# A change to a kernel

A Trainium2 kernel in raw Bass. Each change is traced through the code before it is run; then its result is given, and at the end why.

## The inputs

From the reference program:

~~~python
kernel_name = 'mk_xattn_ffn_d1_seqx_r2_1de055'
~~~

The reference program's inputs, by name, type and shape:

~~~text
x: float32 [2, 1024, 2048]
pos_BxS: int32 [2, 1024]
ctx_1024: float32 [2, 2048, 512]
L0_xattn_attn_read_w: float32 [512, 3, 4]
L0_xattn_attn_read_g: float32 [1536]
L0_xattn_attn_read_b: float32 [1536]
L0_xattn_qkv_w: float32 [3, 512, 512]
L0_xattn_attn_wod_w: float32 [520, 512]
L0_xattn_attn_wab_w: float32 [112, 512]
L0_xattn_attn_wab_b: float32 [112]
L0_xattn_attn_du_w: float32 [512, 8]
L0_xattn_attn_du_b: float32 [512]
L0_xattn_mlp_read_w: float32 [512, 2, 4]
L0_xattn_mlp_read_g: float32 [1024]
L0_xattn_mlp_read_b: float32 [1024]
L0_xattn_mlp_wod_w: float32 [520, 2048]
L0_xattn_mlp_wab_w: float32 [112, 2048]
L0_xattn_mlp_wab_b: float32 [112]
L0_xattn_mlp_du_w: float32 [512, 8]
L0_xattn_mlp_du_b: float32 [512]
L0_ffn_weight_q: int32 [2048, 2048]
L0_ffn_scale: float32 [2048, 32]
L0_ffn_zp: float32 [2048, 32]
L0_ffn_bias: float32 [2048]
~~~

## The kernel

This version passes the check below. Parts that the changes do not touch are left out, as marked.

~~~python
import math
from contextlib import ExitStack
import numpy as np
import concourse.bass as bass
from concourse import mybir
F32 = mybir.dt.float32
F32R = mybir.dt.float32r
I32 = mybir.dt.int32
BF16 = mybir.dt.bfloat16
ALU = mybir.AluOpType
ACT = mybir.ActivationFunctionType
AX = mybir.AxisListType.X
ds = bass.ds
P = 128
B, L, D = 2, 1024, 2048
T = B * L
H, C = 512, 4
RH = 16
HS = H // RH
DR = 8
NH, HD = 16, 32
M = 2048
NA = (C - 1) * RH
NAB = NA + C * RH
NW = H + DR + NAB
G = 64
EPS = 1e-5
TILES = T // P
KD, KH, KM = D // P, H // P, M // P
QT = L // P
HEADS = B * NH
CH = 4
# ... lines 33 to 38 stand in the diff
        self.reg, self.off, self.tiles = reg, off, tiles
    def __sub__(self, n):
        return Step(self.reg, self.off - n, self.tiles)
    def exists(self):
        return self.reg is not None or self.off >= 0
    def at(self, per=1, extra=0):
        if self.reg is None:
            return per * self.off + extra
        return self.reg * per + (self.off * per + extra)
    def turn(self, ring, per, extra=0):
        if self.reg is None:
            return per * (self.off // ring) + extra
        return self.reg * (per // ring) + (self.off // ring * per + extra)
def steps(eng, tiles, depth, unroll, body, peel=0, start=0, after=None):
    head = -(-max(depth, peel) // unroll) * unroll
    turns = (tiles - head) // unroll
    for s in range(start, head):
        body(Step(None, s, tiles), s % unroll, lambda d, s=s: 0 <= s - d < tiles)
    if turns:
        with eng.Fori(0, turns) as i:
            base = i * unroll
            for j in range(unroll):
                body(Step(base, head + j, tiles), j, lambda d: True)
    for s in range(head + turns * unroll, tiles + depth):
        body(Step(None, s, tiles), s % unroll, lambda d, s=s: 0 <= s - d < tiles)
        if after is not None and s >= tiles:
            after(s - tiles)
def count(tile, per, event):
    if tile.reg is None and tile.off >= tile.tiles:
        return per * tile.tiles
    assert per * tile.off + event > 0
    return tile.at(per, event)
# ... lines 71 to 75 left out
TAKEN = []
def allocators(nc, ctx, tag=""):
    def sb(name, shape, dt=F32):
        return ctx.enter_context(nc.sbuf_tensor(tag + name, shape, dt))
    def ps(name, shape, dt=F32):
        return ctx.enter_context(nc.psum_tensor(tag + name, shape, dt))
    def sem(name):
        handle = nc.alloc_semaphore(name=tag + name)
        TAKEN.append(handle)
        return handle
    return sb, ps, sem
def shelf(nc, tag, start, end):
    at = start
    def put(name, shape, dt=F32):
        nonlocal at
        handle = nc.alloc_sbuf_tensor_at(tag + name, shape, dt, offset=at)
        at += -(-4 * math.prod(shape[1:]) // 32) * 32
        assert at <= end, (tag, name, at, end)
        return handle
    return put
# ... lines 96 to 98 left out
def spread(ap, *dims):
    return ap.broadcast_to(list(dims))
def build_constants(nc, ctx, io):
    sb, ps, sem = allocators(nc, ctx, "c_")
    k = {}
    k["ident"] = sb("ident", [P, P])
# ... lines 105 to 108 left out
        sb2, _, sem = allocators(nc, c, "c_")
# ... lines 110 to 134 left out
def build_qkv(nc, io, k, zone):
    HD2 = HD // 2
    with ExitStack() as ctx:
        _, _, sem = allocators(nc, ctx, "s1_")
        O = 3
        OW = O * HD
        sb = shelf(nc, "s1_", zone["keep"], zone["tables"])
# ... lines 142 to 144 left out
        sb = shelf(nc, "s1_", zone["tables"] + 4 * zone["slot"], zone["end"])
# ... lines 146 to 155 left out
        sb = shelf(nc, "s1_", zone["small"], zone["keep"])
# ... lines 157 to 163 left out
        inv = sb("q_inv", [P, HD2])
# ... lines 165 to 167 left out
        w_in, small_in, blk, dve_w, act_w, pe_w, d = (sem(n) for n in
# ... lines 169 to 275 left out
        sb = shelf(nc, "s1_", zone["tables"], zone["tables"] + 4 * zone["slot"])
# ... lines 277 to 295 left out
        sb = shelf(nc, "s1_", zone["raw"], zone["end"])
# ... lines 297 to 595 left out
        return dict(sync=sync, tensor=tensor, scalar=scalar, gpsimd=gpsimd, vector=vector, rows_read=rows_read, stored=stored,
                    state_stored=state_stored, projected=projected, reads_out=reads_out, banks_out=banks_out,
                    outputs_out=outputs_out, values_made=values_made, added=added)
def build_attention(nc, io, k, zone, qkv):
    with ExitStack() as ctx:
        _, _, sem = allocators(nc, ctx, "s2_")
# ... lines 602 to 615 left out
        sb = shelf(nc, "s2_", zone["tables"], zone["end"])
# ... lines 617 to 622 left out
        sb = shelf(nc, "s2_", zone["small"], zone["keep"])
# ... lines 624 to 643 left out
        av_mm, o_ok = sem("av_mm"), sem("o_ok")
        o_out = [sem(f"o_out{i}") for i in range(2)]
        LAST = 4
# ... lines 647 to 655 left out
        def sync_ahead(sp, i):
# ... lines 657 to 687 left out
        def tensor(pe):
            def scores(s, p, g):
# ... lines 690 to 700 left out
                for qi, off in rows[g]:
                    at, kk = off, 0
                    while kk < (qi + 1) * P:
                        n = min((qi + 1) * P - kk, 512 - at % 512)
                        last = kk + n == (qi + 1) * P
# ... lines 706 to 778 left out
        def vector_ahead(dve, i):
            if i == 1:
                for g in range(SG - 1):
                    maxima(dve, Step(None, 0, HEADS), 0, g)
# ... lines 783 to 882 left out
        def outputs_out(pe):
            pe.wait_ge(o_ok, 2 * HEADS)
        return dict(sync_ahead=sync_ahead, sync=sync, vector_ahead=vector_ahead, tensor=tensor, scalar=scalar, gpsimd_ahead=gpsimd_ahead, gpsimd=gpsimd, vector=vector, stored=stored, values_read=values_read,
                    tables_read=tables_read, scores_out=scores_out, outputs_out=outputs_out)
def build_write1(nc, io, k, zone, qkv, att):
    HW = H // 2
    S0 = DR + 1
# ... lines 890 to 893 left out
    with ExitStack() as ctx:
        _, _, sem = allocators(nc, ctx, "s3_")
        sb = shelf(nc, "s3_", zone["keep"], zone["tables"])
        wh = sb("w_wh", [P, KH, NW], F32R)
# ... lines 898 to 918 stand in the diff
        m32 = sb("w_m32", [P, HD])
        flat64 = sb("w_flat", [P, P])
        wraw0 = shelf(nc, "s3_", zone["raw"] + 20 * 1024, zone["end"])("w_raw0", [P, 2, NW])
        wraw1 = shelf(nc, "s3_", zone["raw"] + 8 * 1024, zone["end"])("w_raw1", [P, 2, NW])
        braw = shelf(nc, "s3_", zone["raw"] + 13 * 1024 + 256, zone["end"])("w_braw", [P, NW])
        sb = shelf(nc, "s3_", zone["XB"], zone["XA"])
# ... lines 925 to 927 left out
        sb = shelf(nc, "s3_", zone["E"], zone["end"])
# ... lines 929 to 931 left out
        yn = sb("w_yn", [P, 2, H])
# ... lines 933 to 939 stand in the diff
        psA, psB, psD, psX, psT0, psT1, psR = banks(
# ... lines 941 to 951 stand in the diff
            if i == 2:
                qkv["projected"](sp)
                qkv["added"](sp, TILES)
                sp.sem_inc(k["settled"], 1)
# ... lines 956 to 973 stand in the diff
            dve.tensor_reduce(m32[:], k["ident"][:].rearrange("p (c j) -> p j c", c=C), AX, ALU.max)\
# ... lines 975 to 980 stand in the diff
            pool.memset(spf[:, 0:HD], 0.0).then_inc(ready, 1)
            pool.wait_ge(prep, 2)
            pool.sem_inc(k["settled"], 1)
            pool.wait_ge(rw_in, 16)
            pool.tensor_tensor(spf[:, HD:].rearrange("p (t j) -> p t j", j=HD),
                               spread(rw[:].rearrange("p t o -> p (t o)").unsqueeze(2), P, KD * 2, HD),
                               spread(m32[:].unsqueeze(1), P, KD * 2, HD), ALU.mult).then_inc(ready, 1)
            for part, raw in enumerate((wraw0, wraw1)):
                pool.wait_ge(w_hi, part + 1)
                pool.tensor_tensor(wl[:, 2 * part:2 * part + 2], raw[:], wh[:, 2 * part:2 * part + 2], ALU.subtract)\
                    .then_inc(w_lo, 1)
            pool.wait_ge(w_hi, 3)
# ... lines 993 to 999 stand in the diff
            return io[name][b * HEADS // B:(b + 1) * HEADS // B].rearrange(folded, j=width)
        def load_sums(sp, b):
            att["stored"](sp, (b + 1) * HEADS // B)
# ... lines 1003 to 1006 left out
        def store_inverse(sp, b):
            sp.wait_ge(rec_ok, b + 1)
# ... lines 1009 to 1015 stand in the diff
        ab_mm, pa_ok = sem("ab_mm"), sem("pa_ok")
        dl_mm, dl_ok, d_mm = sem("dl_mm"), sem("dl_ok"), sem("d_mm")
        low_e, relu_ok, sg_ok, den_ok, inv_ok, gate_ok = (sem(n) for n in
            ("low_e", "relu_ok", "sg_ok", "den_ok", "inv_ok", "gate_ok"))
        g_ok, t_ok = sem("g_ok"), sem("t_ok")
        sp_e, delta_ok, ab_ok, bar_ok = sem("sp_e"), sem("delta_ok"), sem("ab_ok"), sem("bar_ok")
        prod_ok, res_ok = sem("prod_ok"), sem("res_ok")
        t_mm, t_ev, r_mm = sem("t_mm"), sem("t_ev"), sem("r_mm")
        n_e, ln_e, yn_ok = sem("n_e"), sem("ln_e"), sem("yn_ok")
        g_mm, g_ev = sem("g_mm"), sem("g_ev")
        st_out = [sem(f"st_out{p}") for p in range(2)]
        t_out = [sem(f"t_out{p}") for p in range(2)]
# ... lines 1028 to 1039 left out
        LAST = 4
# ... lines 1041 to 1049 left out
        def load_state(sp, s, q):
            if (s - 3).exists():
                sp.wait_ge(t_ok, count(s - 3, C, C))
            sp.sem_inc(k["settled"], 1)
            if (s - 3).exists():
                sp.wait_ge(res_ok, count(s - 3, C, SKIP))
            sp.sem_inc(k["settled"], 1)
            sp.dma_start(hin[:, q], io["hsD"][ds((s - 1).at(P), P), :]).then_inc(h_in[q], 16)
        def sync_ahead(sp, i):
# ... lines 1059 to 1062 left out
            if i == 2:
                att["values_read"](sp)
                load_outputs(sp, Step(None, 0, TILES), 0)
                load_inverse(sp, 0)
                att["tables_read"](sp)
# ... lines 1068 to 1075 stand in the diff
                if s.reg is None and s.off == 2:
                    load_sums(sp, 1)
                if s.reg is None and s.off == 3:
                    store_inverse(sp, 1)
                if s.reg is None and s.off == 4:
# ... lines 1081 to 1085 left out
                if live(3):
                    sp.wait_ge(res_ok, count(s - 3, C, C))
                    sp.sem_inc(k["settled"], 1)
                    sp.dma_start(io["hs2"][ds((s - 3).at(P), P), :], res[:, q]).then_inc(st_out[q], 16)
# ... lines 1090 to 1097 left out
        def tensor(pe, after):
# ... lines 1099 to 1116 left out
            def product(s, side, live):
# ... lines 1118 to 1120 left out
                elif live(3):
                    pe.wait_ge(t_ev, count(s - 3, 4, 3))
                elif (s - 2).exists():
                    pe.wait_ge(pa_ok, count(s - 2, 2, 2))
# ... lines 1125 to 1127 left out
                for kt in range(KH):
                    for a, b in ((yh, wh), (yh, wl), (yl, wh)):
                        mm = pe.matmul(bank[:, 0:n], a[:, kt], b[:, kt, cols], start=False,
                                       stop=(kt == KH - 1 and a is yl))
                mm.then_inc(ab_mm, 1)
# ... lines 1133 to 1149 stand in the diff
                    pe.wait_ge(dl_ok, count(s - 1, 1, 1))
                if live(3):
                    pe.wait_ge(t_ev, count(s - 3, 4, (4, 2)[o]))
# ... lines 1153 to 1156 left out
                mm.then_inc(g_mm, 1)
            def deltas(s):
                pe.wait_ge(dl_ok, count(s - 1, 1, 1))
                if (s - 2).exists():
                    pe.wait_ge(res_ok, count(s - 2, C, FIRST + 1))
                pe.matmul(psD[:], dlT[:], du[:], start=True, stop=True).then_inc(d_mm, 1)
            def read(s):
                pe.wait_ge(t_ev, count(s - 3, 4, 4))
# ... lines 1165 to 1171 left out
                                       spf[:, HD + kt * 2 * HD - lead:HD + (kt + 1) * 2 * HD],
                                       start=True, stop=True)
# ... lines 1174 to 1187 stand in the diff
                    turn(s, q, 2)
                if live(1):
                    product(s, 0, live)
                if live(3):
# ... lines 1192 to 1201 stand in the diff
                if live(1):
# ... lines 1203 to 1208 stand in the diff
                act.wait_ge(ab_ok, count(s - 2, 1, 1))
                if c == 0:
                    if (s - 3).exists():
                        act.wait_ge(res_ok, count(s - 3, C, C))
                else:
                    act.wait_ge(res_ok, count(s - 2, C, SKIP if c == 1 else FIRST))
                act.activation((psX, psD, psX)[c][:], ab[:, c], ACT.Exp, scale=-1.0).then_inc(bar_ok, 1)
            def evacuate(s, j):
                act.wait_ge(t_mm, count(s - 3, 4, j + 1))
                if j == 0 and (s - 4).exists():
                    act.wait_ge(r_mm, count(s - 4, 1, 1))
                bank = (psT[0], psT[1], psB, psT[0])[j]
                act.activation(hT[:, 4 * j:4 * j + 4].rearrange("p t j -> p (t j)"), bank[:], ACT.Copy)\
                   .then_inc(t_ev, 1)
# ... lines 1223 to 1304 left out
        def gpsimd(pool, after):
# ... lines 1306 to 1327 left out
            def gains(s, q):
# ... lines 1329 to 1342 left out
                pool.tensor_tensor(slots(g[:, q]), spread(outs.unsqueeze(1), P, C - 1, HS, RH),
                                   rows16(gate[:, 4], C - 1), ALU.mult).then_inc(g_ok, 1)
            def body(s, p, live):
# ... lines 1346 to 1349 left out
                if live(0):
# ... lines 1351 to 1353 left out
                    pool.tensor_tensor(yraw[:], ypart[:, p, 0], ypart[:, p, 1], ALU.add).then_inc(o_ok, 1)
# ... lines 1355 to 1358 left out
                    gains(s, q)
# ... lines 1360 to 1365 stand in the diff
                    dve.wait_ge(ln_e, count(s - 5, 2, 1))
# ... lines 1367 to 1375 left out
            def normalise(s):
                view = psR[:].rearrange("p b (t o j) -> p b t o j", o=2, j=HD)
                dve.wait_ge(ln_e, count(s - 4, 2, 2))
                for o in range(2):
                    if (s - 5).exists():
                        dve.wait_ge(g_mm, count(s - 5, 2, o + 1))
# ... lines 1382 to 1397 left out
            def deltas(s):
# ... lines 1399 to 1405 left out
                dve.tensor_tensor(slots(ab[:]), spread(delta.unsqueeze(1), P, C - 1, HS, RH),
                                  rows16(gate[:, 0], C - 1), ALU.mult).then_inc(ab_ok, 1)
            def skip(s, q):
                dve.wait_ge(ab_ok, count(s - 1, 1, 1))
                dve.wait_ge(t_ok, count(s - 1, C, SKIP))
                dve.tensor_tensor(psD[:], psD[:], t[:, C - 1], ALU.mult).then_inc(prod_ok, 1)
# ... lines 1412 to 1416 left out
                dve.tensor_tensor(block_plane(res[:, q], C - 1), psD[:].rearrange("p (t j) -> p t j", j=HD),
                                  plane(hin[:, q], C - 1).rearrange("p (t j) -> p t j", j=HD), ALU.add)\
                   .then_inc(res_ok, 1)
            def body(s, p, live):
# ... lines 1421 to 1428 stand in the diff
                    update(s, p, 1)
                if live(0):
                    dve.wait_ge(o_mm, count(s, 1, 1))
                    dve.wait_ge(o_ok, count(s, 1, 1))
                    dve.tensor_tensor(psA[:], psA[:], yraw[:], ALU.mult).then_inc(o_norm, 1)
# ... lines 1434 to 1437 left out
                if live(0):
                    dve.wait_ge(y_hi, count(s, 1, 1))
                    dve.tensor_tensor(yl[:].rearrange("p t j -> p (t j)"), psA[:], yh[:].rearrange("p t j -> p (t j)"),
                                      ALU.subtract).then_inc(y_lo, 1)
                if live(1):
                    deltas(s)
                    skip(s, q)
# ... lines 1445 to 1451 stand in the diff
    HW = H // 2
    S0 = DR + 1
    PA, PB = DR + NA + HW, HW + NA + RH
    A0, O0 = S0, S0 + NA
    B0 = O0 + H
    K0 = B0 + NA
    with ExitStack() as ctx:
        _, _, sem = allocators(nc, ctx, "s5_")
# ... lines 1460 to 1466 stand in the diff
        one_c = sb("w_one", [P, 1])
        eps_c = sb("w_eps", [P, 1])
        sb = shelf(nc, "s5_", zone["W"], zone["XB"])
# ... lines 1470 to 1472 left out
        hT = sb("w_hT", [P, KD, P])
        g = sb("w_g", [P, C - 1, H])
# ... lines 1475 to 1481 stand in the diff
        hin = sb("w_hin", [P, 2, D])
        res = sb("w_res", [P, 2, D])
        sb = shelf(nc, "s5_", zone["S"], zone["W"])
# ... lines 1485 to 1488 left out
        sb = shelf(nc, "s5_", zone["S"], zone["S"] + 2 * zone["slot"])
        wraw = sb("w_raw", [P, RW, PT, NW])
# ... lines 1491 to 1493 left out
            ("w_psT0", [P, 512]), ("w_psT1", [P, 512]))
# ... lines 1495 to 1500 stand in the diff
        ab_mm, pa_ok = sem("ab_mm"), sem("pa_ok")
        dl_mm, dl_ok, d_mm = sem("dl_mm"), sem("dl_ok"), sem("d_mm")
        sp_e, relu_ok, sg_ok, den_ok, inv_ok, gate_ok = sem("sp_e"), sem("relu_ok"), sem("sg_ok"), sem("den_ok"), sem("inv_ok"), sem("gate_ok")
        g_ok, t_ok = sem("g_ok"), sem("t_ok")
        delta_ok, ab_ok, bar_ok = sem("delta_ok"), sem("ab_ok"), sem("bar_ok")
        prod_ok, sub_ok, res_ok = sem("prod_ok"), sem("sub_ok"), sem("res_ok")
        st_e, ln_e, xn_ok = sem("st_e"), sem("ln_e"), sem("xn_ok")
        t_mm, t_ev = sem("t_mm"), sem("t_ev")
        st_out = [sem(f"st_out{p}") for p in range(2)]
        t_out = sem("t_out")
        def planes(ap, blocks=False):
            return ap.rearrange("p (t c j) -> p c t j" if blocks else "p (c t j) -> p c t j", c=C, j=HD)
        def cells(ap):
# ... lines 1514 to 1520 left out
        LAST = 5
        def sync_ahead(sp, i):
            if i == 0:
                sp.wait_ge(cleared, 1)
                sp.wait_ge(mlp["x_lo"], 2 * TILES)
                sp.wait_ge(mlp["w_lo"], KM)
# ... lines 1527 to 1533 stand in the diff
        def scalar_ahead(act, i):
# ... lines 1535 to 1541 left out
            act.activation(wh[:, i * PT:(i + 1) * PT], wraw[:, i % RW], ACT.Copy).then_inc(w_hi, 1)
        def vector_ahead(dve, i):
            if i == 0:
                dve.wait_ge(mlp["mm_u"], 7 * KS)
                dve.wait_ge(stored["w_out"], 16 * stored["groups"])
# ... lines 1547 to 1562 stand in the diff
        def load_y(sp, s):
            if (s - 1).exists():
# ... lines 1565 to 1568 left out
            sp.dma_start(yraw[:].rearrange("p t j -> p (t j)"),
                         io["mlpT"][ds(s.at(), 1)].rearrange("o p f -> (o p) f")).then_inc(y_in, 16)
        def sync(sp, after):
            sp.wait_ge(mlp["mm_u"], CHUNKS * KM)
            sp.wait_ge(mlp["mo_ok"], CHUNKS * KM)
            def body(s, p, live):
                if live(2):
# ... lines 1576 to 1578 left out
                    sp.dma_start(hin[:, p], io["hs2"][ds((s - 2).at(P), P), :]).then_inc(h_in[p], 16)
                if live(0):
                    load_y(sp, s)
                if live(4):
                    sp.wait_ge(res_ok, count(s - 4, 1, 1))
                    sp.sem_inc(k["settled"], 1)
                if live(3):
                    sp.dma_start(xin[:], io["xP"][ds((s - 3).at(P), P), :]).then_inc(xin_in, 16)
                if live(4):
                    sp.dma_start(io["x3"][ds((s - 4).at(P), P), :], res[:, p]).then_inc(st_out[p], 16)
                if live(5):
                    sp.wait_ge(t_ev, count(s - 5, 4, 4))
                    sp.sem_inc(k["settled"], 1)
                    sp.dma_start(io["xnT"][ds((s - 5).at(), 1)].rearrange("o p f -> (o p) f"),
                                 hT[:].rearrange("p t j -> p (t j)")).then_inc(t_out, 16)
            steps(sp, TILES, LAST + 1, 2, body, LAST + 2, start=1, after=after)
        def drained(sp):
            sp.wait_ge(t_out, 16 * TILES)
# ... lines 1597 to 1603 stand in the diff
                n = cols.stop - cols.start
                if kt == 0:
                    pe.matmul(bank[:, 0:n], c64[:], brow[:, cols], start=True, stop=False)
                for a, b in ((yh, wh), (yh, wl), (yl, wh)):
                    mm = pe.matmul(bank[:, 0:n], a[:, p, kt], b[:, kt, cols], start=False,
                                   stop=(kt == KM - 1 and a is yl))
# ... lines 1610 to 1620 stand in the diff
                    pe.wait_ge(t_ev, count(s - 5, 4, 4))
                pe.matmul(psT[1][:], dlT[:], du[:], start=True, stop=True).then_inc(d_mm, 1)
            def turn(s, live, j):
                if j == 0:
                    pe.wait_ge(xn_ok, count(s - 4, 1, 1))
                    if live(2):
                        pe.wait_ge(dl_ok, count(s - 2, 1, 1))
# ... lines 1628 to 1630 left out
                else:
                    pe.wait_ge(t_ev, count(s - 4, 4, j - 1))
# ... lines 1633 to 1681 left out
        def scalar(act, after, amid, between, early):
# ... lines 1683 to 1703 left out
            def normalise(s, p):
# ... lines 1705 to 1711 left out
                act.activation(st[:, 5:6], st[:, 3:4], ACT.Copy, scale=st[:, 4:5]).then_inc(ln_e, 1)
# ... lines 1713 to 1716 left out
            def evacuate(s, j):
                act.wait_ge(t_mm, count(s - 4, 4, j + 1))
                if j == 0 and (s - 5).exists():
                    act.wait_ge(t_out, dma_count(s - 5, 1, 1))
                act.activation(hT[:, 4 * j:4 * j + 4].rearrange("p t j -> p (t j)"), psT[j % 2][:], ACT.Copy)\
                   .then_inc(t_ev, 1)
            def body(s, p, live):
# ... lines 1724 to 1726 left out
                    hi_y(act, s, p, 0)
                if live(2):
# ... lines 1729 to 1735 stand in the diff
                        early()
                if live(0):
# ... lines 1738 to 1754 left out
        def gpsimd(pool, after):
# ... lines 1756 to 1775 left out
            def gains(s, p):
# ... lines 1777 to 1780 left out
                pool.tensor_tensor(slots(g[:]), spread(outs.unsqueeze(1), P, C - 1, HS, RH),
                                   rows16(gate[:, 3], C - 1), ALU.mult).then_inc(g_ok, 1)
                if (s - 3).exists():
                    pool.wait_ge(prod_ok, count(s - 3, 1, 1))
                pool.tensor_tensor(t[:, C - 1].rearrange("p (s r) -> p s r", r=RH), outs,
                                   spread(pa[:, p, K0:].unsqueeze(1), P, HS, RH), ALU.mult).then_inc(g_ok, 1)
                pool.wait_ge(g_ok, count(s - 2, 2, 2))
                pool.wait_ge(h_in[p], dma_count(s - 2, 2, 1))
                pool.tensor_tensor(cells(t[:, 0:C - 1]), planes(hin[:, p], blocks=True)[:, 0:C - 1], cells(g[:]),
                                   ALU.subtract).then_inc(t_ok, 1)
# ... lines 1791 to 1796 left out
                    gains(s, p)
            steps(pool, TILES, LAST, 2, body, LAST + 1, after=after)
# ... lines 1799 to 1804 stand in the diff
                dve.tensor_tensor(flat(psAB[:]), flat(psAB[:]), flat(t[:]), ALU.mult).then_inc(prod_ok, 1)
                dve.wait_ge(prod_ok, count(s - 3, 1, 1))
# ... lines 1807 to 1817 left out
                dve.tensor_tensor(res[:, q], flat(psAB[:]), xin[:], ALU.add).then_inc(res_ok, 1)
            def statistics(s, q):
                dve.wait_ge(res_ok, count(s - 3, 1, 1))
# ... lines 1821 to 1827 left out
            def gates(s, p):
                if (s - 3).exists():
                    dve.wait_ge(res_ok, count(s - 3, 1, 1))
# ... lines 1831 to 1836 left out
                delta = psAB[:, C - 1].rearrange("p (s r) -> p s r", r=RH)
# ... lines 1838 to 1843 stand in the diff
                    if not live(1):
# ... lines 1845 to 1848 left out
                elif live(3):
# ... lines 1850 to 1856 stand in the diff
                    hi_y=lambda act, half: hi_y(act, first, 0, half),
                    ab_mm=ab_mm, pa_ok=pa_ok, y_lo=y_lo, t_out=t_out, st_out=st_out, res_ok=res_ok, t_ev=t_ev, drained=drained)
def build_mlp(nc, io, k, zone, w1, plane):
    UNITS = CHUNKS * KM
    WIDE = UNITS - 12
    with ExitStack() as ctx:
        _, _, sem = allocators(nc, ctx, "s4_")
        sb = shelf(nc, "s4_", zone["S"], zone["W"])
# ... lines 1865 to 1869 left out
        sb = shelf(nc, "s4_", zone["W"], zone["XB"])
# ... lines 1871 to 1885 left out
        asked, split = (0, 1, 3, 4), (2, 3, 5, 6)
# ... lines 1887 to 1907 left out
            sp.wait_ge(w1["t_out"][tile % 2], 16 * (tile // 2 + 1))
# ... lines 1909 to 1932 left out
        def sync_ahead(sp, i):
# ... lines 1934 to 2059 left out
        return dict(sync=sync, tensor=tensor, scalar=scalar, vector=vector, sync_ahead=sync_ahead, tensor_ahead=tensor_ahead,
                    scalar_ahead=scalar_ahead, gpsimd_ahead=gpsimd_ahead, mm_u=mm_u, mo_ok=mo_ok, x_lo=x_lo, w_lo=w_lo, spare_out=mo_out[2:], spare=WIDE // 4)
def build_plane(nc, io, k, zone):
    GR = P // (G // C)
    RING = 3
    with ExitStack() as ctx:
        _, _, sem = allocators(nc, ctx, "s7_")
        sb = shelf(nc, "s7_", zone["E"], zone["end"])
# ... lines 2068 to 2075 left out
        def second(i):
# ... lines 2077 to 2110 left out
        return dict(load=load, less_zero=less_zero, times_scale=times_scale, difference=difference, store=store,
                    w_out=w_out, d_out=d_out, groups=C * KH)
def build_ffn(nc, io, k, zone, w2):
    PAIRS = TILES // 2
    HK = KD // 2
# ... lines 2116 to 2167 left out
    with ExitStack() as ctx:
        _, _, sem = allocators(nc, ctx, "s6_")
        W, XA, XB, S, slot = zone["W"], zone["XA"], zone["XB"], zone["S"], zone["slot"]
        sb = shelf(nc, "s6_", W, W + 5 * slot)
# ... lines 2172 to 2179 left out
        sb = shelf(nc, "s6_", start, XA + 7616 + 80896)
# ... lines 2181 to 2186 left out
        sb = shelf(nc, "s6_", XB, XA)
        pool_of += [sb(f"f_acc{n}", [P, H]) for n in range(12, 28)]
        sb = shelf(nc, "s6_", S, W)
# ... lines 2190 to 2192 left out
        sb = shelf(nc, "s6_", W + 6 * slot, W + 7 * slot)
# ... lines 2194 to 2270 left out
        def sync_ahead(sp, i):
# ... lines 2272 to 2401 left out
        def lo_x(dve, u):
            dve.wait_ge(x_hi, u + 1)
            dve.tensor_tensor(xl[u % 4][:], whole_x(u), xh[u % 3][:], ALU.subtract).then_inc(x_lo, 1)
        def lo_piece(dve, n):
            q, kt = n // HK, n % HK
            dve.wait_ge(w_hi, n + 1)
            dve.tensor_tensor(low(q, kt), whole_w(n), high(q, kt), ALU.subtract).then_inc(w_lo, 1)
        def finish(dve, u):
            dve.wait_ge(mm_ok, u + 1)
            for (half, n, sign), cell in zip(product(u)[3], touched(u)):
# ... lines 2412 to 2415 left out
                elif cell not in late or u > late[cell]:
# ... lines 2417 to 2427 stand in the diff
                lo_x(dve, 3)
                finish(dve, 1)
            if i == 1:
                lo_x(dve, 6)
            if i == 2:
                finish(dve, 5)
                lo_x(dve, 7)
                for n in range(HK + 4, 2 * HK):
                    lo_piece(dve, n)
                finish(dve, 6)
        def vector_amid(dve, i):
# ... lines 2439 to 2526 left out
        return dict(sync=sync, tensor=tensor, scalar=scalar, gpsimd=gpsimd, vector=vector, sync_ahead=sync_ahead,
                    tensor_ahead=tensor_ahead, scalar_ahead=scalar_ahead, vector_ahead=vector_ahead, gpsimd_ahead=gpsimd_ahead,
                    tensor_amid=tensor_amid, scalar_amid=scalar_amid, scalar_between=scalar_between, scalar_early=scalar_early, vector_amid=vector_amid)
def build_rest(nc, io, k, zone):
    held = len(TAKEN)
# ... lines 2532 to 2538 stand in the diff
    for handle in spent:
        nc.release_semaphore(handle)
    held = len(TAKEN)
    w2 = build_write2(nc, io, k, zone, mlp, plane, cleared)
    ffn = build_ffn(nc, io, k, zone, w2)
    renewed = TAKEN[held:]
    with nc.Block() as block:
# ... lines 2546 to 2577 left out
        def _(pool):
# ... lines 2579 to 2584 left out
            for handle in renewed:
                pool.sem_clear(handle)
            pool.sem_inc(cleared, 1)
# ... lines 2588 to 2590 left out
        def _(dve):
            def ahead(i):
                if i == 1:
                    w1["prepare_vector"](dve)
                att["vector_ahead"](dve, i)
            qkv["vector"](dve, ahead)
# ... lines 2597 to 2603 stand in the diff
    slot, half = 8 * 1024, 32 * 1024
    zone = {"slot": slot, "half": half, "S": base, "W": base + 3 * slot}
    zone["XB"] = zone["W"] + KS * slot
    zone["XA"] = zone["XB"] + half
    zone["E"] = zone["XA"] + half
# ... lines 2609 to 2619 left out
        io[name] = nc.dram_tensor(name, shape, F32).ap()
# ... lines 2621 to 2623 left out
        zone = lay_out(nc)
# ... lines 2625 to 2676 left out
    io = {n: nc.dram_tensor(n, v.shape, mybir.dt.from_np(v.dtype), kind="ExternalInput").ap() for n, v in arrays.items()}
# ... lines 2678 to 2681 left out
~~~

## The check

Each version is built for the chip and then run in the instruction-level simulator with its race detector on. The run must end, and the outputs must be finite and agree with the reference within bounds. A version can fail by a data race, a semaphore race, a deadlock, NaN or inf, wrong values, a read of memory that it has not written, or a refusal by the build. The simulator fills memory that was never written with NaN and refuses most reads of bytes that still belong to an earlier tile. The race detector takes semaphore waits and drains, with what follows from them, as order. Queue order serves between TensorE's matmuls and transposes, except in the row-tile case below; on another engine it does not order a compute instruction's write after an earlier compute instruction's read, whatever the distance. It also counts as data races, when nothing orders them, two engines on one PSUM bank and 32-partition quadrant, reads included; two matmuls from different row tiles of one tiling mode into one bank and quadrant; and two Pool instructions in which different Q7 cores both read or both write the same 16 partitions, the cores being counted from each operand's start partition. A wait on an engine's compute instruction covers its earlier compute instructions. Most reads of SBUF or PSUM bytes last written under another tensor's name are refused, padding included.

## Change 1, to the kernel above

~~~diff
--- before.py
+++ after.py
@@ -33,6 +33,7 @@
 CHUNKS = TILES // CH
 KS = KM // 2
 NEG = -1e30
+LOW = 32
 EXP_LN_SET = 6
 class Step:
     def __init__(self, reg, off, tiles):
@@ -898,21 +899,24 @@
         wl = sb("w_wl", [P, KH, NW], F32R)
         brow = sb("w_brow", [P, NW], F32R)
         c64 = sb("w_c64", [P, P], F32R)
-        du = sb("w_du", [S0, H])
+        du = sb("w_du", [3 * LOW, H], F32R)
         spf = sb("w_spf", [P, KD * 2 * HD + HD])
-        pick = sb("w_pick", [NH, KH, P])
+        pick = sb("w_pick", [2 * NH, KH, P], F32R)
         pa = sb("w_pa", [P, 2, 1 + NW])
         one_c = sb("w_one", [P, 1])
         eps_c = sb("w_eps", [P, 1])
         gam = sb("w_gam", [P, 2 * KH])
         bet = sb("w_bet", [P, 2 * KH])
+        second = sb("w_second", [P, 1])
+        duraw = nc.alloc_sbuf_tensor_at("s3_w_duraw", [3 * LOW, H], F32, offset=zone["keep"] + 2 * KH * NW * 4 + NW * 4 + P * 4)
         sb = shelf(nc, "s3_", zone["tables"], zone["XB"])
         yraw = sb("w_y", [P, KH * P])
         yh = sb("w_yh", [P, KH, P], F32R)
         yl = sb("w_yl", [P, KH, P], F32R)
-        sb = shelf(nc, "s3_", zone["S"], zone["S"] + 4 * zone["slot"] // 2)
+        sb = shelf(nc, "s3_", zone["S"], zone["S"] + 3 * zone["slot"])
         ypart = sb("w_yp", [P, 2, 2, KH * P])
-        rr = sb("w_rr", [NH, B, L])
+        rr = sb("w_rr", [2 * NH, B, L])
+        rs = sb("w_rs", [2 * NH, B, L], F32R)
         sb = shelf(nc, "s3_", zone["small"] + zone["slot"] // 4 * 3, zone["keep"])
         sums = sb("w_sums", [P, B, HEADS // B * L // P])
         rw = sb("w_rw", [P, KD, 2])
@@ -933,7 +937,8 @@
         gT = sb("w_gT", [P, 2, 2, KH * P])
         sp_ = sb("w_sp", [P, H + NA])
         gate = sb("w_gate", [P, 5, NA])
-        dlT = sb("w_dlT", [S0, P])
+        dlT = sb("w_dlT", [3 * LOW, P], F32R)
+        zd = sb("w_zd", [P, 3 * LOW])
         nst = sb("w_nst", [P, 2, 6])
         nmv = sb("w_nmv", [P, 2, 2])
         nsc = sb("w_nsc", [P, 2, 2])
@@ -941,11 +946,13 @@
             nc, "s3_", ("w_psA", [P, 512]), ("w_psB", [P, 512]), ("w_psD", [P, 512]), ("w_psX", [P, 512]),
             ("w_psT0", [P, 512]), ("w_psT1", [P, 512]), ("w_psR", [P, 2, 512]))
         psT = [psT0, psT1]
-        psL = psT[1][0:S0, 0:P]
+        psL = psT[1][0:3 * LOW, 0:P]
         w_in = [sem(f"w_in{i}") for i in range(2)]
         rw_in, small_in = sem("rw_in"), sem("small_in")
         sums_in, rec_ok, rec_out, rr_in = sem("sums_in"), sem("rec_ok"), sem("rec_out"), sem("rr_in")
         w_hi, prep, w_lo, ready = sem("w_hi"), sem("prep"), sem("w_lo"), sem("ready")
+        du_zero, du_in, du_ok, pick_ok, rs_ok, z_zero, z_ok = (sem(n) for n in
+            ("du_zero", "du_in", "du_ok", "pick_ok", "rs_ok", "z_zero", "z_ok"))
         def prepare_sync(sp, i):
             if i == 0:
                 sp.dma_start(wraw0[:], io["wo1"][:, 0:2]).then_inc(w_in[0], 16)
@@ -956,18 +963,18 @@
                 sp.dma_start(wraw1[:], io["wo1"][:, 2:4]).then_inc(w_in[1], 16)
                 sp.dma_start(rw[:], io["wr2"]).then_inc(rw_in, 16)
                 sp.dma_start(braw[:], io["bsm1"]).then_inc(small_in, 16)
-                sp.dma_start(du[:], io["du1"]).then_inc(small_in, 16)
                 sp.dma_start(gam[:], io["g2"]).then_inc(small_in, 16)
                 sp.dma_start(bet[:], io["b2"]).then_inc(small_in, 16)
+                sp.wait_ge(du_zero, 1)
+                for j in range(3):
+                    sp.dma_start(duraw[j * LOW:j * LOW + S0], io["du1"]).then_inc(du_in, 16)
         def prepare_scalar(act):
             act.wait_ge(prep, 2)
             act.activation(c64[:], flat64[:], ACT.Copy).then_inc(ready, 1)
-            act.activation(pick[:].rearrange("h g (n d) -> h (g n) d", d=HD),
-                           spread(k["ident"][0:NH, 0:NH].unsqueeze(2), NH, NH, HD), ACT.Copy).then_inc(ready, 1)
             for part, raw in enumerate((wraw0, wraw1)):
                 act.wait_ge(w_in[part], 16)
                 act.activation(wh[:, 2 * part:2 * part + 2], raw[:], ACT.Copy).then_inc(w_hi, 1)
-            act.wait_ge(small_in, 64)
+            act.wait_ge(small_in, 48)
             act.activation(brow[:], braw[:], ACT.Copy).then_inc(w_hi, 1)
         def prepare_vector(dve):
             dve.memset(flat64[:], 1.0 / 64).then_inc(prep, 1)
@@ -975,6 +982,7 @@
                .then_inc(prep, 1)
         def prepare_gpsimd(pool):
             qkv["projected"](pool)
+            pool.memset(duraw[:], 0.0).then_inc(du_zero, 1)
             pool.memset(one_c[:], 1.0).then_inc(ready, 1)
             pool.memset(eps_c[:], EPS).then_inc(ready, 1)
             pool.memset(pa[:, :, 0:1], 1.0).then_inc(ready, 1)
@@ -993,7 +1001,7 @@
             pool.sem_inc(k["settled"], 1)
             pool.wait_ge(w_lo, 2)
             pool.tensor_tensor(brow[64:P, :], braw[64:P, :], brow[64:P, :], ALU.subtract).then_inc(ready, 1)
-            pool.wait_ge(ready, 8)
+            pool.wait_ge(ready, 7)
         folded = "n (q j) -> (n q) j"
         width = HEADS // B * L // P
         def half_of(name, b):
@@ -1009,7 +1017,27 @@
             sp.dma_start(half_of("oR", b), sums[:, b]).then_inc(rec_out, 16)
         def load_inverse(sp, b):
             sp.wait_ge(rec_out, 16 * (b + 1))
-            sp.dma_start(rr[:, b], io["oR"][b * NH:(b + 1) * NH]).then_inc(rr_in, 16)
+            for j in range(2):
+                sp.dma_start(rr[j * NH:(j + 1) * NH, b], io["oR"][b * NH:(b + 1) * NH]).then_inc(rr_in, 16)
+        def split_inverse(dve, b):
+            dve.wait_ge(rr_in, 32 * (b + 1))
+            dve.tensor_copy(rs[:, b], rr[:, b]).then_inc(rs_ok, 1)
+            dve.wait_ge(rs_ok, 2 * b + 1)
+            dve.scalar_tensor_tensor(rs[:, b], rr[:, b], second[0:2 * NH, :], rs[:, b], ALU.mult, ALU.subtract).then_inc(rs_ok, 1)
+        def prepare_tables(dve):
+            ident = k["ident"]
+            dve.wait_ge(ready, 7)
+            dve.tensor_tensor(pick[:].rearrange("h g (n d) -> h (g n) d", d=HD),
+                              spread(ident[0:2 * NH, NH:2 * NH].unsqueeze(2), 2 * NH, NH, HD),
+                              spread(ident[0:2 * NH, 0:NH].unsqueeze(2), 2 * NH, NH, HD), ALU.subtract).then_inc(pick_ok, 1)
+            dve.tensor_reduce(second[0:2 * NH, :], ident[0:2 * NH, NH:2 * NH], AX, ALU.max).then_inc(pick_ok, 1)
+            rounded = pa[2 * LOW:, 1, 2 * LOW:2 * LOW + H][0:LOW].bitcast(F32R)
+            dve.wait_ge(du_in, 48)
+            dve.tensor_copy(rounded, duraw[2 * LOW:3 * LOW]).then_inc(du_ok, 1)
+            dve.tensor_copy(du[0:2 * LOW], duraw[0:2 * LOW]).then_inc(du_ok, 1)
+            dve.wait_ge(du_ok, 2)
+            dve.tensor_tensor(du[2 * LOW:3 * LOW], duraw[2 * LOW:3 * LOW], rounded.bitcast(F32), ALU.subtract).then_inc(du_ok, 1)
+            dve.wait_ge(pick_ok, 2)
         o_in = [sem(f"o_in{p}") for p in range(2)]
         o_ok, o_mm, o_norm, y_hi, y_lo = sem("o_ok"), sem("o_mm"), sem("o_norm"), sem("y_hi"), sem("y_lo")
         h_in = [sem(f"h_in{p}") for p in range(2)]
@@ -1068,8 +1096,12 @@
                 load_state(sp, Step(None, 1, TILES), 0)
                 load_outputs(sp, Step(None, 1, TILES), 1)
         def vector_ahead(dve, i):
+            if i == 0:
+                prepare_tables(dve)
             if i == 1:
                 invert_sums(dve, 0)
+            if i == 3:
+                split_inverse(dve, 0)
         def sync(sp, after):
             def body(s, p, live):
                 q = 1 - p
@@ -1133,17 +1165,17 @@
             def spread_sums(s):
                 if (s - 1).exists():
                     pe.wait_ge(pa_ok, count(s - 1, 2, 1))
-                inv = rr[:].rearrange("h b t -> h (b t)")[:, ds(s.at(P), P)]
+                inv = rs[:].rearrange("h b t -> h (b t)")[:, ds(s.at(P), P)]
                 for c in range(KH):
                     mm = pe.matmul(psA[:, c * P:(c + 1) * P], pick[:, c], inv, start=True, stop=True)
                 mm.then_inc(o_mm, 1)
             def turn_small(s, q, live):
-                pe.wait_ge(pa_ok, count(s - 1, 2, 1))
+                pe.wait_ge(z_ok, count(s - 1, 2, 2))
                 if live(3):
                     pe.wait_ge(t_ev, count(s - 3, 4, 2))
                 elif (s - 2).exists():
                     pe.wait_ge(dl_ok, count(s - 2, 1, 1))
-                pe.transpose(psL, pa[:, q, 0:S0], k["ident"][:]).then_inc(dl_mm, 1)
+                pe.transpose(psL, zd[:], k["ident"][:]).then_inc(dl_mm, 1)
             def turn_read(s, o, live):
                 pe.wait_ge(yn_ok, count(s - 4, 2, o + 1))
                 if o == 1 and live(1):
@@ -1174,14 +1206,14 @@
                 mm.then_inc(r_mm, 1)
             att["scores_out"](pe)
             pe.wait_ge(w_lo, 2)
-            pe.wait_ge(ready, 8)
-            pe.wait_ge(rr_in, 16)
+            pe.wait_ge(ready, 7)
+            pe.wait_ge(pick_ok, 2)
+            pe.wait_ge(du_ok, 3)
+            pe.wait_ge(rs_ok, 2)
             def body(s, p, live):
                 q = 1 - p
                 if s.reg is None and s.off == 3:
                     att["outputs_out"](pe)
-                if s.reg is None and s.off == 5:
-                    pe.wait_ge(rr_in, 32)
                 if live(3):
                     turn(s, q, 0)
                     turn(s, q, 1)
@@ -1192,10 +1224,10 @@
                     turn(s, q, 3)
                 if live(1):
                     product(s, 1, live)
+                if live(0):
+                    spread_sums(s)
                 if live(1):
                     turn_small(s, q, live)
-                if live(0):
-                    spread_sums(s)
                 if live(4):
                     turn_read(s, 0, live)
                     turn_read(s, 1, live)
@@ -1203,6 +1235,8 @@
                     deltas(s)
                 if live(3):
                     read(s)
+                if s.reg is None and s.off == 5:
+                    pe.wait_ge(rs_ok, 4)
             steps(pe, TILES, LAST, 2, body, LAST + 2, after=after)
         def scalar(act, after):
             def bar(s, c):
@@ -1360,6 +1394,17 @@
             steps(pool, TILES, LAST, 2, body, LAST + 2, after=after)
         def vector(dve):
             att["outputs_out"](dve)
+            dve.memset(zd[:], 0.0).then_inc(z_zero, 1)
+            dve.wait_ge(z_zero, 1)
+            dve.wait_ge(ready, 7)
+            def split_low(s, q):
+                dve.wait_ge(pa_ok, count(s - 1, 2, 1))
+                if (s - 2).exists():
+                    dve.wait_ge(dl_mm, count(s - 2, 1, 1))
+                cells = zd[:].rearrange("p (g j) -> p g j", j=LOW)
+                dve.tensor_copy(cells[:, 0:3:2, 0:S0].bitcast(F32R), spread(pa[:, q, 0:S0].unsqueeze(1), P, 2, S0)).then_inc(z_ok, 1)
+                dve.wait_ge(z_ok, count(s - 1, 2, 1))
+                dve.tensor_tensor(cells[:, 1, 0:S0].bitcast(F32R), pa[:, q, 0:S0], cells[:, 0, 0:S0], ALU.subtract).then_inc(z_ok, 1)
             def statistics(s):
                 dve.wait_ge(r_mm, count(s - 4, 1, 1))
                 if (s - 5).exists():
@@ -1421,8 +1466,12 @@
                 q = 1 - p
                 if live(4):
                     statistics(s)
+                if s.reg is None and s.off == 5:
+                    split_inverse(dve, 1)
                 if live(2):
                     update(s, p, 0)
+                if live(1):
+                    split_low(s, q)
                 if live(4):
                     normalise(s)
                 if live(2):
@@ -1445,7 +1494,7 @@
                 if s.reg is None and s.off == 2:
                     invert_sums(dve, 1)
             steps(dve, TILES, LAST, 2, body, LAST + 2)
-        return dict(sync_ahead=sync_ahead, vector_ahead=vector_ahead, prepare_sync=prepare_sync, prepare_scalar=prepare_scalar,
+        return dict(kept=[o_ok, o_mm, r_mm, g_mm, g_ok, t_ok, res_ok, t_ev] + t_out, sync_ahead=sync_ahead, vector_ahead=vector_ahead, prepare_sync=prepare_sync, prepare_scalar=prepare_scalar,
                     prepare_vector=prepare_vector, prepare_gpsimd=prepare_gpsimd, sync=sync, tensor=tensor, scalar=scalar, gpsimd=gpsimd, vector=vector, o_ok=o_ok, o_mm=o_mm,
                     r_mm=r_mm, g_mm=g_mm, g_ok=g_ok, t_ok=t_ok, res_ok=res_ok, t_ev=t_ev, t_out=t_out)
 def build_write2(nc, io, k, zone, mlp, stored, cleared):
@@ -1460,7 +1509,8 @@
         sb = shelf(nc, "s5_", zone["XA"], zone["end"])
         brow = sb("w_brow", [P, NW], F32R)
         c64 = sb("w_c64", [P, P], F32R)
-        du = sb("w_du", [S0, H])
+        du = sb("w_du", [3 * LOW, H], F32R)
+        duraw = nc.alloc_sbuf_tensor_at("s5_w_duraw", [3 * LOW, H], F32, offset=zone["XA"] + NW * 4 + P * 4)
         braw = sb("w_braw", [P, NW])
         wl = sb("w_wl", [P, KM, NW], F32R)
         wh = sb("w_wh", [P, KM, NW], F32R)
@@ -1475,7 +1525,8 @@
         pa = sb("w_pa", [P, 2, 1 + NW])
         sp_ = sb("w_sp", [P, H + NA])
         gate = sb("w_gate", [P, 4, NA])
-        dlT = sb("w_dlT", [S0, P])
+        dlT = sb("w_dlT", [3 * LOW, P], F32R)
+        zd = sb("w_zd", [P, 3 * LOW])
         nst = sb("w_nst", [P, 4, 6])
         st = sb("w_st", [P, 6])
         sb = shelf(nc, "s5_", zone["XB"], zone["XA"])
@@ -1495,6 +1546,7 @@
         psT = [psT0, psT1]
         w_in = [sem(f"w_in{i}") for i in range(RW)]
         small_in, w_hi, w_lo, prep, one_ok = (sem(n) for n in ("small_in", "w_hi", "w_lo", "prep", "one_ok"))
+        du_zero, du_in, z_zero, z_ok = sem("du_zero"), sem("du_in"), sem("z_zero"), sem("z_ok")
         y_in, y_hi, y_lo = sem("y_in"), sem("y_hi"), sem("y_lo")
         h_in = [sem(f"h_in{p}") for p in range(2)]
         xin_in = sem("xin_in")
@@ -1527,7 +1579,9 @@
             if i == RW - 1:
                 sp.wait_ge(mlp["mm_u"], 7 * KS)
                 sp.dma_start(braw[:], io["bsm2"]).then_inc(small_in, 16)
-                sp.dma_start(du[:], io["du2"]).then_inc(small_in, 16)
+                sp.wait_ge(du_zero, 1)
+                for j in range(3):
+                    sp.dma_start(duraw[j * LOW:j * LOW + S0], io["du2"]).then_inc(du_in, 16)
             if i >= RW:
                 sp.wait_ge(w_lo, i + 1 - RW)
             sp.dma_start(wraw[:, i % RW], io["wo2"][:, i * PT:(i + 1) * PT]).then_inc(w_in[i % RW], 16)
@@ -1547,16 +1601,25 @@
                 dve.wait_ge(stored["d_out"], 16 * stored["groups"] // 2)
                 for out in mlp["spare_out"]:
                     dve.wait_ge(out, 16 * mlp["spare"])
+                dve.wait_ge(cleared, 1)
+                dve.memset(duraw[:], 0.0).then_inc(du_zero, 1)
             if i == RW:
                 dve.memset(one_c[:], 1.0).then_inc(one_ok, 1)
                 dve.memset(eps_c[:], EPS).then_inc(one_ok, 1)
                 dve.memset(psT[0][:, 0:P], 1.0 / 64).then_inc(prep, 1)
                 dve.wait_ge(prep, 1)
                 dve.tensor_copy(c64[:], psT[0][:, 0:P]).then_inc(prep, 1)
-                dve.wait_ge(small_in, 32)
+                dve.wait_ge(small_in, 16)
                 dve.tensor_copy(brow[:], braw[:]).then_inc(prep, 1)
                 dve.wait_ge(prep, 3)
                 dve.tensor_tensor(brow[64:P, :], braw[64:P, :], brow[64:P, :], ALU.subtract).then_inc(prep, 1)
+                dve.wait_ge(prep, 4)
+                rounded = braw[2 * LOW:3 * LOW, 0:H].bitcast(F32R)
+                dve.wait_ge(du_in, 48)
+                dve.tensor_copy(rounded, duraw[2 * LOW:3 * LOW]).then_inc(prep, 1)
+                dve.tensor_copy(du[0:2 * LOW], duraw[0:2 * LOW]).then_inc(prep, 1)
+                dve.wait_ge(prep, 6)
+                dve.tensor_tensor(du[2 * LOW:3 * LOW], duraw[2 * LOW:3 * LOW], rounded.bitcast(F32), ALU.subtract).then_inc(prep, 1)
             dve.wait_ge(w_hi, i + 1)
             part = slice(i * PT, (i + 1) * PT)
             dve.tensor_tensor(wl[:, part], wraw[:, i % RW], wh[:, part], ALU.subtract).then_inc(w_lo, 1)
@@ -1597,7 +1660,7 @@
             for out in st_out:
                 sp.wait_ge(out, 16 * TILES // len(st_out))
         def tensor(pe, after, amid):
-            pe.wait_ge(prep, 4)
+            pe.wait_ge(prep, 7)
             pe.wait_ge(w_lo, parts)
             def multiply(p, kt, side):
                 bank, cols = (psA, slice(0, PA)) if side == 0 else (psB, slice(PA, NW))
@@ -1610,11 +1673,10 @@
                 if kt == KM - 1:
                     mm.then_inc(ab_mm, 1)
             def turn_small(s):
-                pe.wait_ge(pa_ok, count(s - 2, 2, 1))
-                pe.wait_ge(one_ok, 3)
+                pe.wait_ge(z_ok, count(s - 2, 2, 2))
                 if (s - 5).exists():
                     pe.wait_ge(t_ev, count(s - 5, 4, 3))
-                pe.transpose(psT[0][0:S0, 0:P], pa[:, s.off % 2, 0:S0], k["ident"][:]).then_inc(dl_mm, 1)
+                pe.transpose(psT[0][0:3 * LOW, 0:P], zd[:], k["ident"][:]).then_inc(dl_mm, 1)
             def deltas(s):
                 pe.wait_ge(dl_ok, count(s - 2, 1, 1))
                 if (s - 5).exists():
@@ -1729,7 +1791,7 @@
                     act.wait_ge(dl_mm, count(s - 2, 1, 1))
                     if (s - 3).exists():
                         act.wait_ge(d_mm, count(s - 3, 1, 1))
-                    act.activation(dlT[:], psT[0][0:S0, 0:P], ACT.Copy).then_inc(dl_ok, 1)
+                    act.activation(dlT[:], psT[0][0:3 * LOW, 0:P], ACT.Copy).then_inc(dl_ok, 1)
                     if not live(1):
                         amid()
                     elif not live(0):
@@ -1799,6 +1861,17 @@
         def vector(dve, after, amid):
             dve.wait_ge(mlp["mm_u"], CHUNKS * KM)
             dve.memset(pa[:, :, 0:1], 1.0).then_inc(one_ok, 1)
+            dve.memset(zd[:], 0.0).then_inc(z_zero, 1)
+            dve.wait_ge(z_zero, 1)
+            dve.wait_ge(one_ok, 3)
+            def split_low(s, p):
+                dve.wait_ge(pa_ok, count(s - 2, 2, 1))
+                if (s - 3).exists():
+                    dve.wait_ge(dl_mm, count(s - 3, 1, 1))
+                cells = zd[:].rearrange("p (g j) -> p g j", j=LOW)
+                dve.tensor_copy(cells[:, 0:3:2, 0:S0].bitcast(F32R), spread(pa[:, p, 0:S0].unsqueeze(1), P, 2, S0)).then_inc(z_ok, 1)
+                dve.wait_ge(z_ok, count(s - 2, 2, 1))
+                dve.tensor_tensor(cells[:, 1, 0:S0].bitcast(F32R), pa[:, p, 0:S0], cells[:, 0, 0:S0], ALU.subtract).then_inc(z_ok, 1)
             def update(s, q):
                 dve.wait_ge(bar_ok, count(s - 3, 1, 1))
                 dve.wait_ge(t_ok, count(s - 3, 1, 1))
@@ -1838,6 +1911,8 @@
                 dve.tensor_tensor(slots(psAB[:, 0:C - 1]), spread(delta.unsqueeze(1), P, C - 1, HS, RH),
                                   rows16(gate[:, 0], C - 1), ALU.mult).then_inc(ab_ok, 1)
             def body(s, p, live):
+                if live(2) and live(1):
+                    split_low(s, p)
                 if live(3):
                     update(s, 1 - p)
                 if live(2):
@@ -1850,7 +1925,8 @@
                     amid(2)
                 if live(3):
                     statistics(s, 1 - p)
-            steps(dve, TILES, LAST, 2, body, LAST + 1, after=after)
+            last = Step(None, TILES + 1, TILES)
+            steps(dve, TILES, LAST, 2, body, LAST + 1, after=lambda i: after(i, lambda: split_low(last, 1)))
         first = Step(None, 0, TILES)
         return dict(sync=sync, tensor=tensor, scalar=scalar, gpsimd=gpsimd, vector=vector, sync_ahead=sync_ahead,
                     scalar_ahead=scalar_ahead, vector_ahead=vector_ahead, load_y=lambda sp: load_y(sp, first),
@@ -2417,11 +2493,14 @@
                     dve.wait_ge(b_ok, bias_of[cell] + 1)
                 last_add[cell] = u
                 dve.tensor_tensor(acc(cell)[:], acc(cell)[:], psF[u % 2][:], ALU.add if sign > 0 else ALU.subtract).then_inc(y_ok, 1)
-        def vector_ahead(dve, i):
+        def vector_ahead(dve, i, split):
             if i == 0:
                 lo_x(dve, 0)
                 lo_x(dve, 1)
-                for n in range(HK):
+                lo_piece(dve, 0)
+                lo_piece(dve, 1)
+                split()
+                for n in range(2, HK):
                     lo_piece(dve, n)
                 lo_x(dve, 2)
                 finish(dve, 0)
@@ -2532,7 +2611,9 @@
     qkv = build_qkv(nc, io, k, zone)
     att = build_attention(nc, io, k, zone, qkv)
     spent = TAKEN[held:]
+    first = len(TAKEN)
     w1 = build_write1(nc, io, k, zone, qkv, att)
+    spent += [handle for handle in TAKEN[first:] if not any(handle is kept for kept in w1["kept"])]
     plane = build_plane(nc, io, k, zone)
     mlp = build_mlp(nc, io, k, zone, w1, plane)
     cleared = nc.alloc_semaphore(name="cleared")
@@ -2597,7 +2678,7 @@
             att["vector"](dve, lambda i: w1["vector_ahead"](dve, i))
             w1["vector"](dve)
             mlp["vector"](dve, w2["vector_ahead"])
-            w2["vector"](dve, lambda i: ffn["vector_ahead"](dve, i), lambda i: ffn["vector_amid"](dve, i))
+            w2["vector"](dve, lambda i, split: ffn["vector_ahead"](dve, i, split), lambda i: ffn["vector_amid"](dve, i))
             ffn["vector"](dve)
 def lay_out(nc):
     base = -(-nc.sbuf_base // 1024) * 1024
~~~

### Trace

Step 1, inventory.
- `LOW = 32`.
- write1 shapes: `du` becomes `[96, H]` F32R, with `duraw` F32 at a fixed offset. `pick` becomes 32 rows F32R. New `second`. `rr` becomes 32 rows, new `rs` F32R, and the shelf end moves to `S + 3*slot`. `dlT` becomes 96 rows F32R, new `zd`. `psL` covers 96 partitions.
- write1 semaphores: seven new ones. `ready` goes 8 to 7, `small_in` 64 to 48, `rr_in` counts 32 per half.
- write1 code: `split_inverse`, `prepare_tables`, `split_low`; `spread_sums` moves ahead of `turn_small`; PE waits change; a `kept` list is returned.
- write2: the same split for `du`, with `prep` 4 to 7. The last `split_low` is passed into the ffn's `vector_ahead`.
- `build_rest`: write1's unkept semaphores join `spent`.

Step 2, does `duraw` sit on `du` exactly? In write1, wh and wl take 4*632*4 = 10112 bytes each, brow 2528, c64 512; all are multiples of 32. The offset `keep + 2*KH*NW*4 + NW*4 + P*4` equals du's. In write2, `XA + 2528 + 512` is du after brow and c64. The alias is exact, so every write of `du` is in place over identical bytes.

Step 3, are all 96 rows written under the name `du` before PE reads? `memset(duraw)` gives `du_zero`. Three DMAs write rows 0-8, 32-40 and 64-72 after `sp.wait_ge(du_zero, 1)`. DVE waits `du_in` 48, the full count. The copies write du[0:64], and the subtract writes du[64:96] after `du_ok` 2, so the earlier read of duraw[64:96] is finished. PE waits `du_ok` 3, or `prep` 7 in write2.

Step 4, is the scratch for `rounded` safe? In write1 it is pa[64:96, 1, 64:576], inside 633 columns. It is next overwritten by a projection evacuation, which needs `ab_mm`, and PE waited `du_ok` 3 before any product. In write2 it is braw[64:96, 0:512], after `prep` 4, when brow's last read of braw is done. Inputs start at partition 64 together, so their quadrants agree.

Step 5, counts.
- `ready`: ACT c64 gives 1; Pool one_c, eps_c, pa, spf zero, spf product and brow give 6. That is 7.
- `small_in`: braw, gam, bet give 48.
- write2 `prep`: memset, c64, brow, brow low, rounded, du, du low give 7.
- `one_ok`: 2 plus the pa memset is 3, now waited by DVE before `split_low`.

Step 6, arithmetic of the inverse. `pick` is ident[:, 16:32] minus ident[:, 0:16]: rows 0-15 hold -1, rows 16-31 hold +1. `second` is 0 then 1. After the second instruction, rows 0-15 of rs hold -round(r), rows 16-31 hold r - round(r). The product is round(r) plus the remainder. The second instruction waits `rs_ok` 1, or 3 for b=1. Values are sound.

Step 7, arithmetic of the deltas. zd groups 0 and 2 hold the rounded x, group 1 the remainder, other columns zero. Against du's rounded, rounded, remainder groups the sum is xh*dh + xl*dh + xh*dl. Only the product of both remainders is dropped. The transpose runs on fp32 and dlT is written as F32R; with `zd` and `duraw` zeroed first, nothing undefined enters the 96-row contraction.

Step 8, is `zd` reused too early? In write1, at s=2, `split_low` handles tile 1 and waits `dl_mm` 1, tile 0's transpose. At s=10 it handles tile 9 and waits 9. At s=16, tile 15 waits 15. `z_ok` is 2 per tile: PE waits 2(s-1)+2, and the second instruction waits 2(s-1)+1. The pa read precedes `z_ok`, hence the transpose, `dl_mm` and the dlT evacuation. The write1 evacuation and pa writer lines are left out; the write2 dlT line is on ACT.

Step 9, can `rr_in` be met by the wrong half? `split_inverse(dve, 0)` waits 32. The second half's loads need `rec_ok` 2 from `invert_sums(dve, 1)`, which DVE issues at s=2 of write1, after that wait. So 32 means the first half only.

Step 10, does PE see half 1 in time? TILES is 16 and each half has 8 tiles. The head is max(4, 6) = 6, so s=5 is unrolled. PE waits `rs_ok` 4 at the end of s=5, and tile 8 comes later. DVE's `split_inverse(dve, 1)` at s=5 follows `statistics`, which needs `r_mm` of tile 1 from PE's body 4. No cycle there. The load at sync's s=4 is in an omitted line.

Step 11, can `split_low` deadlock in write1? It waits the first `pa_ok` of tile s-1. PE issues that product in body s after turns that rest on res_ok of tile s-3, finished by earlier DVE work. `bar(s, 2)` wants FIRST, which `update(s, p, 0)` gives before `split_low`. `spread_sums` before `turn_small` still waits `pa_ok`, so psA is free. ACT's full order is left out; no printed line makes the cycle.

Step 12, `vector_ahead` with i == 3. If attention's DVE depth is LAST = 4, `after` runs for i = 0..3. That `steps` call is left out. By i = 3 the last attention body is past, and sync's `load_inverse(sp, 0)` needs `rec_ok` 1 from i == 1.

Step 13, space of `rs`. ypart 2*2*512*4 = 8192, rr 8192, rs 8192 total 24576 = 3*slot exactly, so `at <= end` holds. Whether `small` lies inside that third slot is set in omitted `lay_out` lines. This is the least visible point. Loads of rr follow `att["values_read"]`.

Step 14, write2's last split. In the body it runs when live(2) and live(1): s = 2..16, tiles 0..14. `last` has s=17, tile 15, slot 1, matching 17 % 2. `after(0)` at s=16 reaches `split()` once, after two pieces, ahead of PE's `turn_small` at s=17. It needs ACT to make `x_hi` 2 and `w_hi` 2 before its dlT wait in body 17. The ACT lines are partly hidden; the reduced prefix before `split()` removes the dependency on later pieces. Loop trips: s=6, p=0, pa slot 0 holds tile 4. That is right.

Step 15, the semaphores released. `kept` holds every handle that write1 exports. Pool clears `renewed` after waits in omitted lines, so ordering against write1's final waits cannot be read. DVE's new early increment of `du_zero` is guarded by `dve.wait_ge(cleared, 1)`. Sync's `cleared` wait at i == 0 precedes its `du_zero` wait.

Step 16, write2's `memset(duraw)` against earlier occupants. It follows `mm_u` 7*KS, the plane stores and `spare_out`, the waits under which DVE writes the neighbouring brow. Sync's wait for `du_zero` comes after its own `mm_u` wait.

Step 17, weighing. Printed lines show no fault. The riskiest new access is the in-place rounding of `du` over `duraw`, closed by `dve.wait_ge(du_ok, 2)` and `dve.wait_ge(prep, 6)`. Residual risk is the third slot under rs and Pool's clear of write1's semaphores, where a fault would be a data or semaphore race. The forecast is a pass.

Verdict before the run: it passes the check (chance of passing: 66 in 100).

### Result

The version passed the check. It also gave the right result on a Trainium2 chip.

## Why change 1 passed

A near version failed with a semaphore race:

~~~text
SemaphoreRace: DVE (I-17721) increments semaphore 249:s5_du_zero from 0 to 1 but is not ordered after Pool (I-14894), which cleared it: on hardware the increment may land before that and be discarded.
~~~

From that version to this one:

~~~diff
--- before.py
+++ after.py
@@ -1602,4 +1602,5 @@
                 for out in mlp["spare_out"]:
                     dve.wait_ge(out, 16 * mlp["spare"])
+                dve.wait_ge(cleared, 1)
                 dve.memset(duraw[:], 0.0).then_inc(du_zero, 1)
             if i == RW:
@@ -1911,5 +1912,5 @@
                                   rows16(gate[:, 0], C - 1), ALU.mult).then_inc(ab_ok, 1)
             def body(s, p, live):
-                if live(2):
+                if live(2) and live(1):
                     split_low(s, p)
                 if live(3):
@@ -1925,5 +1926,6 @@
                 if live(3):
                     statistics(s, 1 - p)
-            steps(dve, TILES, LAST, 2, body, LAST + 1, after=after)
+            last = Step(None, TILES + 1, TILES)
+            steps(dve, TILES, LAST, 2, body, LAST + 1, after=lambda i: after(i, lambda: split_low(last, 1)))
         first = Step(None, 0, TILES)
         return dict(sync=sync, tensor=tensor, scalar=scalar, gpsimd=gpsimd, vector=vector, sync_ahead=sync_ahead,
@@ -2492,9 +2494,12 @@
                 last_add[cell] = u
                 dve.tensor_tensor(acc(cell)[:], acc(cell)[:], psF[u % 2][:], ALU.add if sign > 0 else ALU.subtract).then_inc(y_ok, 1)
-        def vector_ahead(dve, i):
+        def vector_ahead(dve, i, split):
             if i == 0:
                 lo_x(dve, 0)
                 lo_x(dve, 1)
-                for n in range(HK):
+                lo_piece(dve, 0)
+                lo_piece(dve, 1)
+                split()
+                for n in range(2, HK):
                     lo_piece(dve, n)
                 lo_x(dve, 2)
@@ -2674,5 +2679,5 @@
             w1["vector"](dve)
             mlp["vector"](dve, w2["vector_ahead"])
-            w2["vector"](dve, lambda i: ffn["vector_ahead"](dve, i), lambda i: ffn["vector_amid"](dve, i))
+            w2["vector"](dve, lambda i, split: ffn["vector_ahead"](dve, i, split), lambda i: ffn["vector_amid"](dve, i))
             ffn["vector"](dve)
 def lay_out(nc):
~~~

The easiest place to break is the new `dve.memset(duraw[:], 0.0).then_inc(du_zero, 1)` in write2. `du_zero` is one of the `renewed` handles, which Pool clears with `pool.sem_clear(handle)` before `pool.sem_inc(cleared, 1)`. The memset stands at `i == 0`, ahead of `dve.wait_ge(w_hi, i + 1)`, so without a further wait DVE would increment a write2 semaphore before it has waited on anything that follows the clear. The waits printed before it, on `mm_u`, the plane stores and `spare_out`, order the memory but not the clear. `dve.wait_ge(cleared, 1)` supplies that order. Sync's own `sp.wait_ge(cleared, 1)` does not cover DVE here.

The near version lacks that line, and its message names the pair: DVE I-17721 takes `s5_du_zero` from 0 to 1, unordered after Pool I-14894, which cleared it. On hardware the increment might be discarded, and sync's `sp.wait_ge(du_zero, 1)` would then likely never pass (not run). The rule, that an increment meant to follow a clear must be ordered after that clear, comes from the message.

The near version also places the splits of write2 differently; its message says nothing of them. Elsewhere, `du` written in place over `duraw` is kept right by `dve.wait_ge(du_ok, 2)` and `dve.wait_ge(prep, 6)`.

The trace in hindsight. Step 15 decided it: it names `dve.wait_ge(cleared, 1)` as the guard of the early `du_zero` increment, which is what the near version lacked. Step 17 ranked the in-place `du` as riskiest instead, and left Pool's clear as an open doubt.

The counts recompute: `ready` 7, `prep` 7, `small_in` 48, ypart, rr and rs together 24576 bytes, tiles 0 to 14 plus 15 split.

Steps 4 and 8 to 15 lean in part on left-out lines; step 11 also on the unprinted value of `FIRST`. The simulator result settles the doubts about the third slot, ACT's order and the clear for the simulator; the separate chip run gave the right result.

To carry over. When a change adds an engine's first increment of a semaphore that another engine clears for reuse, check that this engine itself waits, directly or through a chain, on something after the clear.
